# A change to a kernel

A Trainium2 kernel in raw Bass. Each change is traced through the code before it is run; then its result is given, and at the end why.

## The inputs

From the reference program:

~~~python
kernel_name = 'mk_macaron_d2_jaxref_r4_281ae0'
~~~

The reference program's inputs, by name, type and shape:

~~~text
L0_attn_x: float32 [16, 512, 256]
L0_attn_Wqkv: float32 [3, 768, 256]
L0_attn_bqkv: float32 [3, 768]
L0_attn_Wout: float32 [3, 256, 256]
L0_attn_bout: float32 [3, 256]
L0_ffn_W_up: float32 [1024, 256]
L0_ffn_W_down: float32 [256, 1024]
L0_ffn_W_q: float32 [512, 256]
L0_ffn_keys: float32 [4, 64, 2, 64]
L0_ffn_down_embed: float32 [1024, 256]
L0_ffn_up_embed: float32 [1024, 256]
L1_attn_Wq: float32 [256, 256]
L1_attn_Wk: float32 [256, 256]
L1_attn_Wv: float32 [256, 256]
L1_ffn_W_r: float32 [256, 256]
L1_ffn_W_k: float32 [256, 256]
L1_ffn_W_v: float32 [256, 256]
L1_ffn_mu_r: float32 [256]
L1_ffn_mu_k: float32 [256]
~~~

## The kernel

This version passes the check below. Parts that the changes do not touch are left out, as marked.

~~~python
import itertools
from contextlib import ExitStack
import numpy as np
import concourse.bass as bass
from concourse import mybir
from concourse.alu_op_type import AluOpType as ALU
ACT = mybir.ActivationFunctionType
AX = mybir.AxisListType
F32 = mybir.dt.float32
F32R = mybir.dt.float32r
P = 128
B, S, D = 16, 512, 256
N = B * S
DC = D // P
EPS = 1e-5
class Turn:
    def __init__(self, group, step, unroll):
        self.group, self.step, self.unroll = group + step // unroll if step // unroll else group, step % unroll, unroll
# ... lines 19 to 22 left out
    def exists(self, first=0, last=None):
        if not isinstance(self.group, int):
            return True
        n = self.group * self.unroll + self.step
        return n >= first and (last is None or n < last)
    def times(self, per, plus):
        return self.group * (self.unroll * per) + (self.step * per + plus)
    def rows(self, size, offset=0, count=None):
# ... lines 31 to 34 left out
    def mark(self, instruction, name=None):
        assert name is None or name in self.marks
        instruction.then_inc(self.sem, self.inc)
    def wait(self, engine, turn, name=None, alone=False):
        at = self.marks.index(name) + 1 if name else len(self.marks)
        n = len(self.marks) * self.inc
        engine.wait_ge(self.sem, turn.times(n, at * self.inc))
        if alone:
            engine.nop(nofuse=True)
# ... lines 44 to 54 left out
class Memory:
    def __init__(self, nc, ctx, name, sems=None):
        self.nc, self.ctx, self.name, self.sems = nc, ctx, name, ctx if sems is None else sems
    def sbuf(self, name, *shape, dt=F32):
        return self.ctx.enter_context(self.nc.sbuf_tensor(f"{self.name}_{name}", [P, *shape], dt))
    def psum(self, name, *shape):
        return self.ctx.enter_context(self.nc.psum_tensor(f"{self.name}_{name}", [P, *shape], F32))
    def sem(self, name):
        return self.sems.enter_context(self.nc.semaphore(f"{self.name}_{name}"))
    def track(self, name, *marks, inc=1):
        return Track(self.sem(name), *(marks or (name,)), inc=inc)
# ... lines 66 to 72 left out
        self.tiles, self.x_of, self.half = tiles, x_of, half
# ... lines 74 to 103 left out
def slot_wait(e, tracks, t):
    k = len(tracks)
    e.wait_ge(tracks[t.step % k].sem, t.group * (16 * (t.unroll // k)) + 16 * (t.step // k + 1))
def row_tiles(a, t):
    return a[t.rows(S), :].rearrange("(v p) d -> p v d", p=P)
HEADS, KEYS, TOP = 4, 64, 8
# ... lines 110 to 112 left out
V = 2
EC = EXPERTS // P
HALF = EC // 2
def expert_ffn(nc, name, src, dst, w, s_add):
    with ExitStack() as ctx:
# ... lines 118 to 123 left out
        ident, half = m.sbuf("ident", P), m.sbuf("half", 1)
        xt = [m.sbuf(f"xt{k}", V, D) for k in range(8)]
        yt = [m.sbuf(f"yt{k}", V, D) for k in range(2)]
# ... lines 127 to 129 left out
        ex = [m.sbuf(f"ex{k}", V, 2 * HEADS * KEYS) for k in range(2)]
# ... lines 131 to 136 left out
        z, rz = (m.sbuf(k, V, HEADS) for k in ("z", "rz"))
# ... lines 138 to 149 left out
        p_y = m.psum("p_y", V, D)
# ... lines 151 to 158 left out
        t_hT, a_hT, d_hT = m.track("t_hT"), m.track("a_hT"), m.track("d_hT")
        t_sim = m.track("t_sim", "0", "1")
        a_sim, d_neg = m.track("a_sim", "0", "1"), m.track("d_neg", "0", "1")
        a_ex = m.track("a_ex", "0", "1")
# ... lines 163 to 165 left out
        d_rz = m.track("d_rz", "z0", "rz0", "z1", "rz1")
# ... lines 167 to 178 left out
        count, unroll = N // (V * P), 16
        rows = lambda a, t: a[t.rows(V * P), :].rearrange("(v p) d -> p v d", p=P)
        first, end = Turn(0, 0, unroll), Turn(count // unroll - 1, unroll - 1, unroll)
        with nc.Block() as block:
            @block.sync
            def _(sp):
                def load(t):
                    k = t.step % 8
                    sp.dma_start(xt[k][:], rows(src, t)).then_inc(s_ld[k].sem, 16)
                def store(t):
                    k = t.step % 2
                    d_out.wait(sp, t, "1")
                    sp.dma_start(rows(dst, t), yt[k][:]).then_inc(s_st[k].sem, 16)
                load(first)
                sp.dma_start(ident[:], w["ident"]).then_inc(s_id, 16)
# ... lines 194 to 216 left out
            def _(pool):
# ... lines 218 to 223 left out
                def scores(t, v, heads):
                    a_ex.wait(pool, t, str(v))
# ... lines 226 to 239 left out
                def tails(t, v):
                    d_rz.wait(pool, t, f"rz{v}")
# ... lines 242 to 254 left out
                def lower(n):
                    k, t, c = split[n]
                    pool.wait_ge(s_hi, n + 1)
                    pool.tensor_tensor(t[1][:, c, :], raw[n], t[0][:, c, :].bitcast(F32), ALU.subtract).then_inc(s_up, 1)
# ... lines 259 to 303 left out
            def _(pe):
                def turn_h(t):
                    a_h.wait(pe, t)
                    if (t - 1).exists():
                        a_sim.wait(pe, t - 1, "1")
                    for v in range(V):
                        for c in range(DC):
                            last = pe.transpose(p_sim[:, (c * V + v) * P:(c * V + v + 1) * P],
                                                h[:, v, c * P:(c + 1) * P], ident[:])
                    t_hT.mark(last)
                def similar(t, v):
                    if v == 0:
                        a_hT.wait(pe, t)
                        d_hT.wait(pe, t)
# ... lines 318 to 436 left out
            def _(act):
                def normed(t):
# ... lines 439 to 441 left out
                    if (t - 1).exists():
                        t_hT.wait(act, t - 1)
# ... lines 444 to 447 left out
                def turn_h(t):
                    t_hT.wait(act, t)
                    a_hT.mark(act.copy(hT[t.step % 4][0][:].rearrange("p c n -> p (c n)"), p_sim[:]))
# ... lines 451 to 487 left out
                def upper(n):
# ... lines 489 to 546 left out
            def _(dve):
# ... lines 548 to 556 left out
                def maxes(t, v, picks):
                    if picks[0] == 0:
                        a_ex.wait(dve, t, str(v), alone=True)
# ... lines 560 to 582 left out
                def inverse(t, v):
                    d_top.wait(dve, t, f"best{v}")
                    d_rz.mark(dve.tensor_reduce(z[:, v, :], te[:, v, :, 0:TOP], AX.X, ALU.add), f"z{v}")
                    d_rz.wait(dve, t, f"z{v}")
# ... lines 587 to 620 left out
                def lower(n):
                    k, t, c = split[n]
                    dve.wait_ge(s_hi, n + 1)
                    dve.tensor_tensor(t[1][:, c, :], raw[n], t[0][:, c, :].bitcast(F32), ALU.subtract).then_inc(s_lo, 1)
                dve.memset(kt, 0.0).then_inc(s_z, 1)
                dve.memset(half[:], -0.5).then_inc(s_z, 1)
# ... lines 627 to 629 left out
                dve.tensor_tensor(ws[1][:].rearrange("p c n -> p (c n)"), p_dot[:],
                                  ws[0][:].rearrange("p c n -> p (c n)").bitcast(F32), ALU.subtract).then_inc(s_ws, 1)
# ... lines 632 to 684 left out
def channel_mix(nc, sems, name, src, dst, w, prior=None):
    stage = Stage()
    with ExitStack() as ctx:
        m = Memory(nc, ctx, name, sems)
        T, RING = S // P, 5
# ... lines 690 to 697 left out
        mu, rest = m.sbuf("mu", 2, DC), m.sbuf("rest", 2, DC)
        ident, half = m.sbuf("ident", P), m.sbuf("half", 1)
# ... lines 700 to 707 left out
        yt = [m.sbuf(f"yt{k}", T, D) for k in range(2)]
# ... lines 709 to 715 left out
        a_h, t_hT = m.track("a_h"), m.track("t_hT")
# ... lines 717 to 727 left out
        def load_weights(sp):
            sp.dma_start(ident[:], w["ident"]).then_inc(s_id, 16)
# ... lines 730 to 741 left out
        def sync(sp, after=None):
            for n in range(B):
# ... lines 744 to 746 left out
                sp.dma_start(row_tiles(dst, at_(n)), yt[n % 2][:]).then_inc(s_st[n % 2].sem, 16)
# ... lines 748 to 758 left out
        def lower(pool, n, x, mark):
# ... lines 760 to 780 left out
        def turn_h(pe, n):
            if n == 0:
                pe.wait_ge(s_id, 16)
            a_h.wait(pe, at_(n))
            if n:
                d_mix.wait(pe, at_(n - 1))
            elif prior:
                prior.scores_read(pe)
            for v in range(T):
                for c in range(DC):
                    last = pe.transpose(p_tr[:, c, v * P:(v + 1) * P], h[:, v, c * P:(c + 1) * P], ident[:])
            t_hT.mark(last)
# ... lines 793 to 829 left out
        def tensor(pe, after=None):
# ... lines 831 to 852 left out
        def scalar(act):
            def scale(n):
                g_shift.wait(act, at_(n))
                if n:
                    t_hT.wait(act, at_(n - 1))
# ... lines 858 to 861 left out
            def former(n):
                t_hT.wait(act, at_(n))
# ... lines 864 to 869 left out
            def upper(n, x, mark):
# ... lines 871 to 907 left out
        def clear(dve):
            dve.memset(half[:], -0.5).then_inc(s_z, 1)
# ... lines 910 to 916 left out
        def rests(dve):
            dve.wait_ge(s_mu, 32)
            dve.tensor_scalar(rest[:], mu[:], -1.0, 1.0, ALU.mult, ALU.add).then_inc(s_z, 2)
        def weight(dve, n):
            dve.wait_ge(s_hi, n + 1)
            hi, lo = (wk, wr)[n]
            dve.tensor_tensor(lo[:], raw[n][:], hi[:].bitcast(F32), ALU.subtract).then_inc(s_lo, 1)
# ... lines 924 to 957 left out
        def vector(dve, after=None):
# ... lines 959 to 973 left out
    stage.root, stage.ready, stage.turn_h, stage.clear, stage.front, stage.rests = root, ready, turn_h, clear, front, rests
# ... lines 975 to 979 left out
MH, HD = 16, D // 16
SLOT = 32
BR = 2
SEGS = S // P
BRANCH_WEIGHT = float(np.float32(1) / np.float32(3))
def dilated_attention(nc, name, src, dst, w):
    with ExitStack() as ctx:
        m = Memory(nc, ctx, name)
        UR = BR * SEGS
        QUAD = 4
# ... lines 990 to 992 left out
        wq, wk, wv = ([[m.sbuf(f"w{n}{br}{k}", DC, D, dt=F32R) for k in "hl"] for br in range(BR)] for n in "qkv")
        wo = m.sbuf("wo", BR, DC, D)
        bq, bk, bv = (m.sbuf(k, BR, DC) for k in ("bq", "bk", "bv"))
        par, bqs = m.sbuf("par", 2), m.sbuf("bqs", BR, DC)
        spread = m.sbuf("spread", DC, P, dt=F32R)
        bvr = m.sbuf("bvr", BR, DC, P)
        bo, bos = m.sbuf("bo", BR, D), m.sbuf("bos", 3, D)
        ident, half = m.sbuf("ident", P), m.sbuf("half", 1)
        xt = [m.sbuf(f"xt{k}", SEGS, D) for k in range(2)]
        xb = [m.sbuf(f"xb{k}", SEGS, D) for k in range(2)]
        yt = [m.sbuf(f"yt{k}", SEGS, D) for k in range(2)]
        h = m.sbuf("h", SEGS, D)
        hT = [[m.sbuf(f"hT{r}{k}", DC, S, dt=F32R) for k in "hl"] for r in range(2)]
        qT = [[m.sbuf(f"qT{br}{k}", DC, S, dt=F32R) for k in "hl"] for br in range(BR)]
        kz = [[m.sbuf(f"kz{br}{k}", DC, 2, S, dt=F32R) for k in "hl"] for br in range(BR)]
        full = [m.sbuf(f"full{k}", S) for k in range(2)]
        k_hi, k_lo = [m.sbuf(f"k{k}h", S, dt=F32R) for k in range(2)], m.sbuf("kl", S, dt=F32R)
# ... lines 1010 to 1016 stand in the diff
        rep = m.sbuf("rep", DC, P)
        raw = [ex[n // 2][:].rearrange("p i n q -> p (i n q)")[:, n % 2 * BR * DC * D:(n % 2 + 1) * BR * DC * D]
               .rearrange("p (r c d) -> p r c d", r=BR, c=DC) for n in range(3)]
# ... lines 1020 to 1032 stand in the diff
        s_hi, s_lo, s_p = m.sem("s_hi"), m.sem("s_lo"), m.sem("s_p")
        SETUP = 3
        quads = [str(b) for b in range(QUAD)]
        s_ld = [m.track(f"s_ld{k}", inc=16) for k in range(2)]
        s_st = [m.track(f"s_st{k}", inc=16) for k in range(2)]
        norm = Norm(m, SEGS, lambda r: xt[r.step % 2], half)
        g_xb, g_qk, g_kl = m.track("g_xb"), m.track("g_qk"), m.track("g_kl")
        parts = [str(b) for b in range(UR)]
# ... lines 1041 to 1047 stand in the diff
        ur_of = lambda t: t.step % UR
# ... lines 1049 to 1056 stand in the diff
            u, r = ur_of(t), row_of(t)
            return (r + 1, u + UR - EARLY) if u < EARLY else (r + 2, u - EARLY)
        def natural(a, br):
# ... lines 1060 to 1066 left out
        with nc.Block() as block:
            @block.sync
            def _(sp):
# ... lines 1070 to 1072 left out
                sp.dma_start(ident[:], w["ident"]).then_inc(s_id, 16)
# ... lines 1074 to 1078 left out
                for k in range(2):
                    sp.dma_start(rep[k * SLOT:(k + 1) * SLOT], w["spread"]).then_inc(s_w, 16)
                sp.dma_start(bo[:].rearrange("p r d -> p (r d)"),
                             w["abo"].rearrange("(o r) d -> o (r d)", o=1).to_broadcast([P, BR * D])).then_inc(s_w, 16)
                sp.dma_start(wo[:], w["ao"].rearrange("r (c p) d -> p r c d", p=P)).then_inc(s_w, 16)
                def store(r):
                    d_y.wait(sp, r)
                    sp.dma_start(row_tiles(dst, r), yt[r.step % 2][:]).then_inc(s_st[r.step % 2].sem, 16)
                def step(r):
                    if (r + 2).exists(last=rows):
# ... lines 1089 to 1093 left out
                turns(sp, rows, ROWS, step)
                store(last_row)
                for k in range(2):
                    sp.wait_ge(s_st[k].sem, 16 * (rows // 2))
            @block.gpsimd
            def _(pool):
                pool.wait_ge(s_c, 1)
                def biased(r):
                    slot_wait(pool, s_ld, r)
                    if (r - 2).exists():
                        d_y.wait(pool, r - 2)
# ... lines 1105 to 1107 left out
                def scale(r):
                    k = r.step % 2
                    norm.g_ln.wait(pool, r, "rstd", alone=True)
                    if (r - 1).exists():
                        t_hT.wait(pool, r - 1, "7", alone=True)
# ... lines 1113 to 1116 left out
                def split_qk(t):
# ... lines 1118 to 1129 left out
                    for n, part in enumerate((hi, k_lo)):
                        if n:
                            g_kl.wait(pool, k_mark)
                        for e in range(2):
                            last = pool.tensor_tensor(kz[br][n][:, c, e, :], part[:].bitcast(F32),
                                                      par[:, e:e + 1].to_broadcast([P, S]), ALU.mult)
# ... lines 1136 to 1143 left out
                def step(t):
                    u, r = ur_of(t), row_of(t)
                    if u == 2 and (r + 2).exists(last=rows):
                        norm.root(pool, r + 2)
                        scale(r + 2)
                    if u == 7 and (r + 1).exists(last=rows):
# ... lines 1150 to 1154 left out
            def _(pe):
                pe.wait_ge(s_id, 16)
                def turn_h(r, b):
                    norm.d_h.wait(pe, r)
                    v, c = b // DC, b % DC
                    t_hT.mark(pe.transpose(p_h, h[:, v, c * P:(c + 1) * P], ident[:]), str(b))
                def project(t, c):
                    br, j, r = ur_of(t) // SEGS, t.step % SEGS, row_of(t)
                    if c == 0:
                        if br == 0 and j == 0:
                            d_hT.wait(pe, r, "7")
# ... lines 1166 to 1168 left out
                    last = matmul_split(pe, p_pr[:], [a[:, c, i * P:(i + 1) * P] for a in wt],
# ... lines 1170 to 1180 left out
                    t_v.mark(last)
                def scores(t):
                    br, j = ur_of(t) // SEGS, t.step % SEGS
# ... lines 1184 to 1214 stand in the diff
                    a_v.wait(pe, t)
                    if (t - 1).exists():
                        d_o.wait(pe, t - 1)
                    evicted(pe, t)
                    for c in range(DC):
                        for odd in range(2):
                            for b in range(QUAD):
                                lhs = va[br][:, j, QUAD * c + b, 2 * odd:2 * odd + 2, :].rearrange("p a d -> p (a d)")
                                last = pe.matmul(p_o[SLOT * b:SLOT * (b + 1), c, :], lhs, exT[t.step % 2][:, b, 2 * c + odd, :],
                                                 start=odd == 0, stop=odd == 1)
                    t_av.mark(last)
                def repeat(t):
                    d_rzT.wait(pe, t)
                    if (t - 1).exists():
                        a_rep.wait(pe, t - 1)
                    if (t + 1 + SEGS).exists(last=units):
                        a_v.wait(pe, t + 1 + SEGS)
                    for c in range(DC):
# ... lines 1233 to 1242 stand in the diff
                        for c in range(DC):
                            last = pe.matmul(p_last[v], oT[last_row.step % 2][br][:, c, v * P:(v + 1) * P], wo[:, br, c, :],
                                             start=br == c == 0, stop=(br, c) == (BR - 1, DC - 1))
                        t_y.mark(last, str(BR * v + br))
                norm.d_h.wait(pe, first_row)
                for b in range(UR):
                    c, v = b // SEGS, b % SEGS
                    t_hT.mark(pe.transpose(p_s[c][:, v, :], h[:, v, c * P:(c + 1) * P], ident[:]), str(b))
                for j in range(SEGS):
                    pe.wait_ge(s_lo, BR if j < DC else 3 * BR)
                    for c in range(DC):
                        project(first_unit + j, c)
                    pe.wait_ge(s_lo, 2 * BR)
                    value(first_unit + j)
                    if j == 1:
                        norm.d_h.wait(pe, first_row + 1)
                        for b in range(UR - EARLY):
                            v, c = b // DC, b % DC
                            t_hT.mark(pe.transpose(p_s[2 + b // SEGS][:, b % SEGS, :], h[:, v, c * P:(c + 1) * P], ident[:]), str(b))
# ... lines 1262 to 1265 left out
                for br in range(BR):
                    for c in range(DC):
                        last = pe.matmul(p_ox[:, 1, :], bvr[:, br, c, :], wo[:, br, c, :],
                                         start=br == c == 0, stop=(br, c) == (BR - 1, DC - 1))
                last.then_inc(s_b, 1)
                pe.wait_ge(s_c, SETUP)
                d_hT.wait(pe, first_row + 1, str(UR - EARLY - 1))
                def step(t):
                    u, r = ur_of(t), row_of(t)
                    next_row, part = part_of(t)
                    before, ahead = (t - 1).exists(), (t + SEGS).exists(last=units)
                    scores(t)
                    if before:
                        turn_ex(t - 1, 3)
                    if (t + AHEAD).exists(last=units):
                        project(t + AHEAD, 0)
                        project(t + AHEAD, 1)
                    if ahead:
# ... lines 1284 to 1294 stand in the diff
                        pe.wait_ge(s_b, 4)
                    if next_row.exists(last=rows):
                        turn_h(next_row, part)
# ... lines 1298 to 1300 left out
                turn_ex(last_unit, 3)
                d_ex.wait(pe, last_unit, "2")
                d_o.wait(pe, last_unit - 1)
                put_last(0)
                turn_rz(last_unit)
                attend(last_unit)
                repeat(last_unit)
                put_last(1)
                d_o.wait(pe, last_unit)
# ... lines 1310 to 1312 left out
            def _(act):
                def project(t):
# ... lines 1315 to 1319 left out
                    if j >= DC:
                        hi, bias, scale = qT[br][0][:, c, :], bqs[:, br, c:c + 1], HD ** -0.5
                    else:
                        hi, bias, scale = k_hi[t.step % 2][:], bk[:, br, c:c + 1], 1.0
                    for out in (full[t.step % 2][:], hi):
                        last = act.activation(placed(out, br), natural(p_pr[:], br), ACT.Identity, bias=bias, scale=scale)
# ... lines 1326 to 1328 left out
                    t_v.wait(act, t)
                    a_v.mark(act.copy(va[br][:, j, :, 0:4:3, :], p_v.rearrange("p (h two d) -> p h two d", two=2, d=HD)))
                def exps(t, quads):
                    if quads[0] == 0 and (t - 2).exists():
                        t_ex.wait(act, t - 2, "3")
# ... lines 1334 to 1340 stand in the diff
                    t_rep.wait(act, t)
                    if (t - 1).exists():
                        d_o.wait(act, t - 1)
                    a_rep.mark(act.copy(rep[:], p_rep))
                def upper(n):
                    act.wait_ge(s_raw[n], 16)
                    for br in range(BR):
                        act.copy(split[n][1][br][0][:], raw[n][:, br]).then_inc(s_hi, 1)
                upper(0)
                upper(1)
                for c in range(DC):
                    t_hT.wait(act, first_row, str((c + 1) * SEGS - 1))
                    act.copy(hT[0][0][:, c, :].rearrange("p (v n) -> p v n", n=P), p_s[c][:]).then_inc(d_hi.sem, SEGS)
                upper(2)
# ... lines 1355 to 1368 left out
                        project(t + AHEAD)
                turns(act, units, ROWS * UR, step)
                repeat(last_unit)
# ... lines 1372 to 1378 stand in the diff
                def turn_h(r, b):
                    v, c = b // DC, b % DC
                    t_hT.wait(dve, r, str(b))
                    hi, lo = (x[:, c, v * P:(v + 1) * P] for x in hT[r.step % 2])
                    d_hi.mark(dve.tensor_copy(hi, p_h), str(b))
                    d_hi.wait(dve, r, str(b))
# ... lines 1385 to 1412 stand in the diff
                    a_rep.wait(dve, t)
                    to = oT[r.step % 2][br]
                    if br == 0:
                        to = to[:, :, j * P:(j + 1) * P]
                    else:
# ... lines 1418 to 1434 stand in the diff
                    if v == 0:
                        g_xb.wait(dve, r)
                        slot_wait(dve, s_st, r - 2)
                    dve.scalar_tensor_tensor(out=yt[r.step % 2][:, v, :], in0=p_last[v], scalar=BRANCH_WEIGHT,
                                             in1=xb[r.step % 2][:, v, :], op0=ALU.mult, op1=ALU.add).then_inc(d_y.sem, BR)
                def evict(t):
# ... lines 1441 to 1451 stand in the diff
                        put_out(r - 1, u)
                def statistics(r):
# ... lines 1454 to 1466 left out
                def lower(n):
                    dve.wait_ge(s_raw[n], 16)
                    for br in range(BR):
                        dve.wait_ge(s_hi, BR * n + br + 1)
                        dve.tensor_tensor(split[n][1][br][1][:], raw[n][:, br], split[n][1][br][0][:].bitcast(F32),
                                          ALU.subtract).then_inc(s_lo, 1)
                statistics(first_row)
                norm.scale(dve, first_row, h)
                lower(0)
                lower(1)
                dve.wait_ge(s_p, 16 * 4)
                dve.tensor_copy(bvr[:], bv[:].unsqueeze(3).to_broadcast([P, BR, DC, P]))
                dve.tensor_scalar(bqs[:], bq[:], HD ** -0.5, None, ALU.mult).then_inc(s_c, 1)
                for c in range(DC):
                    d_hi.wait(dve, first_row, str((c + 1) * SEGS - 1))
                    hi, lo = (x[:, c, :].rearrange("p (v n) -> p v n", n=P) for x in hT[0])
                    dve.tensor_tensor(lo, p_s[c][:], hi.bitcast(F32), ALU.subtract).then_inc(d_hT.sem, SEGS)
                lower(2)
                statistics(first_row + 1)
                t_hT.wait(dve, first_row, "7")
                norm.scale(dve, first_row + 1, h)
                t_hT.wait(dve, first_row + 1, str(SEGS - 1))
                hi, lo = (x[:, :, 0:2 * P].rearrange("p c (v n) -> p v c n", n=P) for x in hT[1])
                four = p_s[2][:].rearrange("p (v c) n -> p v c n", c=DC)
                dve.tensor_copy(hi, four).then_inc(d_hi.sem, SEGS)
                d_hi.wait(dve, first_row + 1, str(SEGS - 1))
                dve.tensor_tensor(lo, four, hi.bitcast(F32), ALU.subtract).then_inc(d_hT.sem, SEGS)
                for b in range(SEGS, UR - EARLY):
                    v, c = b // DC, b % DC
                    t_hT.wait(dve, first_row + 1, str(b))
                    hi, lo = (x[:, c, v * P:(v + 1) * P] for x in hT[1])
                    d_hi.mark(dve.tensor_copy(hi, p_s[3][:, b - SEGS, :]), str(b))
                    d_hi.wait(dve, first_row + 1, str(b))
                    d_hT.mark(dve.tensor_tensor(lo, p_s[3][:, b - SEGS, :], hi.bitcast(F32), ALU.subtract), str(b))
                dve.wait_ge(s_w, 16 * 4)
                dve.tensor_copy(spread[0:2 * SLOT], rep[0:2 * SLOT])
                dve.tensor_tensor(bos[:, 0, :], bo[:, 0, :], bo[:, 1, :], ALU.add).then_inc(s_b, 1)
                dve.wait_ge(s_b, 2)
                dve.tensor_tensor(bos[:, 1, :], p_ox[:, 1, :], bos[:, 0, :], ALU.add).then_inc(s_b, 1)
                dve.wait_ge(s_b, 3)
                dve.tensor_scalar(bos[:, 2, :], bos[:, 1, :], BRANCH_WEIGHT, None, ALU.mult).then_inc(s_b, 1)
                def step(t):
# ... lines 1509 to 1513 left out
                    maximum(t, 1)
                    if before:
# ... lines 1516 to 1522 stand in the diff
                        means(r + 2)
                    maximum(t, 2)
# ... lines 1525 to 1528 left out
                    if u == 1 and (r + 2).exists(last=rows):
                        half_statistics(r + 2, 1)
                    turned(t, 1)
                    turned(t, 2)
                turns(dve, units, ROWS * UR, step)
                evict(last_unit)
# ... lines 1535 to 1541 stand in the diff
                for v in range(1, SEGS):
                    put_last(v)
UNSEEN = 1e-9
NB = S // P
MASK = 2.0 ** 100
def batch_attention(nc, sems, name, src, dst, w, prior):
    stage = Stage()
    with ExitStack() as ctx:
        m = Memory(nc, ctx, name, sems)
        G, GB = 8, 2
# ... lines 1552 to 1556 left out
        with ExitStack() as early:
# ... lines 1558 to 1561 left out
            qT = [e.sbuf(f"qT{k}", NB - 1, DC, P) for k in range(2)]
# ... lines 1563 to 1568 left out
        yt = [m.sbuf(f"yt{k}", GB, D) for k in range(2)]
        yt += [at[4][:, 4 * k:4 * k + 4].rearrange("p (g x) s -> p g (x s)", g=GB) for k in range(2)]
# ... lines 1571 to 1573 left out
        ident, half = m.sbuf("ident", P), m.sbuf("half", 1)
# ... lines 1575 to 1578 left out
        norm = Norm(m, NB, lambda t: xt[t.step % 3], half)
        p_s = m.psum("p_s", B, P)
        p_o = m.psum("p_o", RING, GB, D)
        raw = [q_blk[:, B - 2 * (n + 1):B - 2 * n].rearrange("p a c s -> p a (c s)") for n in range(3)]
        hT = [(hT_hi[b], hT_lo[b % LATE]) for b in range(B)]
        p_tr, p_q = (p_s[:, 8 * k:8 * k + 8].rearrange("p (c x) s -> p c (x s)", c=DC) for k in range(2))
# ... lines 1585 to 1592 left out
        t_hT, a_hT, d_hT = m.track("t_hT"), m.track("a_hT"), m.track("d_hT")
# ... lines 1594 to 1597 left out
        t_s, d_sub, a_e = (m.track(k, *banks) for k in ("t_s", "d_sub", "a_e"))
# ... lines 1599 to 1602 left out
        t_o, d_y = m.track("t_o"), m.track("d_y")
# ... lines 1604 to 1626 left out
        def open_sync(sp):
            load(sp, 0)
            sp.dma_start(ident[:], w["ident"]).then_inc(s_id, 16)
# ... lines 1630 to 1635 left out
        def sync(sp, after):
# ... lines 1637 to 1641 left out
            for n in range(B):
                a_q.wait(sp, at_(n), "row")
                sp.dma_start(queries[:, :, n].rearrange("p g c s -> p g (c s)"),
                             qT[n % 2][:].rearrange("p g c s -> p g (c s)")).then_inc(s_qs[n % 2].sem, 16)
# ... lines 1646 to 1650 left out
            def queries_for(qb):
                for k in range(4):
                    t_s.wait(sp, at_(last_of[qb + 1]), str(k))
                    sp.dma_start(q_blk[:, 4 * k:4 * k + 4], queries[:, qb, 4 * k:4 * k + 4]).then_inc(s_q[k].sem, 16)
            def put(some):
                for n in some:
                    d_y.wait(sp, at_(n))
                    sp.dma_start(rows_of(dst, n), yt[buffer[n]][:]).then_inc(s_y[buffer[n]], 16)
# ... lines 1659 to 1671 left out
            t_s.wait(sp, at_(last_of[0]))
# ... lines 1673 to 1684 left out
        def turn_h(pe, n):
            norm.d_h.wait(pe, at_(n))
            if n:
                d_hT.wait(pe, at_(n - 1))
            for v in range(NB):
                for c in range(DC):
                    last = pe.transpose(p_tr[:, c, v * P:(v + 1) * P], h[:, v, c * P:(c + 1) * P], ident[:])
            t_hT.mark(last)
# ... lines 1693 to 1697 left out
        def outputs_read(e):
            d_y.wait(e, at_(NB * G - 1))
        def tensor(pe, after):
            def query(n):
                a_hT.wait(pe, at_(n))
                d_hT.wait(pe, at_(n))
# ... lines 1704 to 1766 left out
            def outputs(some):
                for n in some:
# ... lines 1769 to 1774 left out
                    if n >= RING:
                        d_y.wait(pe, at_(n - RING))
# ... lines 1777 to 1814 left out
        def scalar(act):
            def turned(n):
                t_hT.wait(act, at_(n))
# ... lines 1818 to 1831 left out
            for n in range(B):
# ... lines 1833 to 1839 left out
                if n == 0:
# ... lines 1841 to 1843 left out
                    act.copy(one_r[:], ident[:]).then_inc(s_hi, 1)
# ... lines 1845 to 1891 left out
        def scale(dve, n):
            if n:
                t_hT.wait(dve, at_(n - 1))
            norm.scale(dve, at_(n), h)
        def weight(dve, n, ws):
            dve.wait_ge(s_hi, n + 1)
            dve.tensor_tensor(ws[1][:], raw[n], ws[0][:].bitcast(F32), ALU.subtract).then_inc(s_lo, 1)
        def first_row(dve):
            dve.memset(unseen[:], UNSEEN).then_inc(s_z, 1)
            dve.memset(half[:], -0.5).then_inc(s_z, 1)
# ... lines 1902 to 1907 left out
        def vector(dve, after):
# ... lines 1909 to 1920 left out
            def weigh(n):
                a, e = at[n % AT], scr
                t_s.wait(dve, at_(n))
# ... lines 1924 to 1995 left out
def clear_semaphores(nc):
    used = sorted(nc.released_uncleared_semaphores)
    assert set(range(used[0], used[-1] + 1)) <= set(nc.free_semaphores)
    with nc.Block() as block:
        @block.gpsimd
        def _(pool):
            pool.sem_clear(range(used[0], used[-1] + 1))
def mix_and_attend(nc, src, dst, w):
    with ExitStack() as sems:
# ... lines 2005 to 2008 left out
        with nc.Block() as block:
            @block.sync
            def _(sp):
# ... lines 2012 to 2016 left out
            def _(pool):
# ... lines 2018 to 2022 left out
            def _(pe):
# ... lines 2024 to 2028 left out
            def _(act):
# ... lines 2030 to 2033 left out
            def _(dve):
# ... lines 2035 to 2086 left out
~~~

## The check

Each version is built for the chip and then run in the instruction-level simulator with its race detector on. The run must end, and the outputs must be finite and agree with the reference within bounds. A version can fail by a data race, a semaphore race, a deadlock, NaN or inf, wrong values, a read of memory that it has not written, or a refusal by the build. The simulator fills memory that was never written with NaN and refuses most reads of bytes that still belong to an earlier tile.

## Change 1, to the kernel above

~~~diff
--- before.py
+++ after.py
@@ -1010,7 +1010,7 @@
         va = [m.sbuf(f"va{br}", SEGS, MH // 2, 4, HD) for br in range(BR)]
         mneg = m.sbuf("mneg", QUAD, QUAD)
         z = [m.sbuf(f"z{k}", QUAD, QUAD) for k in range(2)]
-        rz, rz_hl = m.sbuf("rz", MH), m.sbuf("rz_hl", 2 * SLOT)
+        rz = m.sbuf("rz", 2, SLOT)
         rzT = m.sbuf("rzT", P, dt=F32R)
         ex = [m.sbuf(f"ex{k}", QUAD, QUAD, P) for k in range(2)]
         exT = [m.sbuf(f"exT{k}", QUAD, QUAD, P) for k in range(2)]
@@ -1020,13 +1020,17 @@
         split = (("ak", wk), ("av", wv), ("aq", wq))
         oT = [[m.sbuf(f"oT{r}{br}", DC, S) for br in range(BR)] for r in range(2)]
         p_s = [m.psum(f"p_s{i}", QUAD, P) for i in range(QUAD)]
-        p_t, p_pr = m.psum("p_t", QUAD, P), m.psum("p_pr", 512)
-        p_e = [*p_s[0:QUAD - 1], p_t]
+        p_spare, p_pr = m.psum("p_t", QUAD, P), m.psum("p_pr", 512)
+        p_unit = [(*p_s, p_spare)]
+        for _ in range(1, B * BR * SEGS):
+            s0, s1, s2, s3, spare = p_unit[-1]
+            p_unit.append((spare, s0, s2, s1, s3))
+        scored = lambda t: p_unit[t.group * t.unroll + t.step][0:QUAD]
+        turned_to = lambda t: [p_unit[t.group * t.unroll + t.step][k] for k in (4, 0, 1, 3)]
         p_vr, p_ox = m.psum("p_vr", 2, D), m.psum("p_ox", 2, D)
         p_v, p_rep = p_vr[:, 0, :], p_vr[:, 1, :].rearrange("p (c n) -> p c n", c=DC)
         p_o = p_ox[:, 0, :].rearrange("p (c n) -> p c n", c=DC)
-        p_last = [p_s[v][:, 0:2, :].rearrange("p n k -> p (n k)") for v in range(SEGS)]
-        p_y, p_h = p_ox[:, 1, :], p_t[:, 1, :]
+        p_y, p_h = p_ox[:, 1, 0:P], p_ox[:, 1, P:2 * P]
         s_w, s_id, s_c, s_b = m.sem("s_w"), m.sem("s_id"), m.sem("s_c"), m.sem("s_b")
         rows, units = B, B * UR
         s_raw = [m.sem(f"s_raw{n}") for n in range(3)]
@@ -1041,7 +1045,7 @@
         t_hT, d_hi, d_hT = (m.track(k, *parts) for k in ("t_hT", "d_hi", "d_hT"))
         t_qk, a_qk, t_v, a_v = (m.track(k) for k in ("t_qk", "a_qk", "t_v", "a_v"))
         t_s, d_max, a_ex, t_ex, d_ex = (m.track(k, *quads) for k in ("t_s", "d_max", "a_ex", "t_ex", "d_ex"))
-        d_rz, t_rz, d_rzT = m.track("d_rz", "whole", "upper", "lower"), m.track("t_rz"), m.track("d_rzT")
+        d_rz, t_rz, d_rzT = m.track("d_rz"), m.track("t_rz"), m.track("d_rzT", "upper", "lower")
         t_av, t_rep, a_rep, d_o = (m.track(k) for k in ("t_av", "t_rep", "a_rep", "d_o"))
         t_y, d_y = m.track("t_y", *parts), m.track("d_y", *parts)
         row_of = lambda t: Turn(t.group, t.step // UR, ROWS)
@@ -1049,8 +1053,12 @@
         first_unit, first_row = Turn(0, 0, ROWS * UR), Turn(0, 0, ROWS)
         last_unit = Turn(units // (ROWS * UR) - 1, ROWS * UR - 1, ROWS * UR)
         last_row = Turn(rows // ROWS - 1, ROWS - 1, ROWS)
+        p_last = [p_unit[-1][k][:, 0:2, :].rearrange("p n k -> p (n k)") for k in (4, 0, 1, 2)]
         def evicted(e, t):
             u, r = ur_of(t), row_of(t)
+            next_row, part = part_of(t)
+            if next_row.exists(last=rows):
+                d_hT.wait(e, next_row, str(part))
             if (r - 1).exists():
                 d_y.wait(e, r - 1, str(u))
         def part_of(t):
@@ -1184,31 +1192,26 @@
                     if j == 0:
                         g_qk.wait(pe, t + (SEGS - 1))
                     if (t - 1).exists():
-                        a_ex.wait(pe, t - 1, "3")
                         d_ex.wait(pe, t - 1, "2")
                     for c in range(DC):
                         for n, (q, k) in enumerate(((0, 1), (1, 0), (0, 0))):
                             for i in range(QUAD):
                                 lanes = slice(i * SLOT, (i + 1) * SLOT)
-                                mm = pe.matmul(p_s[i][:, 2 * c:2 * c + 2, :], qT[br][q][lanes, c, j * P:(j + 1) * P],
+                                mm = pe.matmul(scored(t)[i][:, 2 * c:2 * c + 2, :], qT[br][q][lanes, c, j * P:(j + 1) * P],
                                                kz[br][k][lanes, c, :, j * P:(j + 1) * P], start=n == 0, stop=n == 2)
                                 if (c, n) == (DC - 1, 2):
                                     t_s.mark(mm, str(i))
                 def turn_ex(t, i):
                     a_ex.wait(pe, t, str(i))
-                    if i == QUAD - 1:
-                        if (t - 1).exists():
-                            d_rzT.wait(pe, t - 1)
-                        next_row, part = part_of(t)
-                        if next_row.exists(last=rows):
-                            d_hT.wait(pe, next_row, str(part))
+                    if i == 0 and (t - 1).exists():
+                        d_rzT.wait(pe, t - 1)
                     for n in range(QUAD):
-                        last = pe.transpose(p_e[i][:, n, :], ex[t.step % 2][:, i, n, :], ident[:])
+                        last = pe.transpose(turned_to(t)[i][:, n, :], ex[t.step % 2][:, i, n, :], ident[:])
                     t_ex.mark(last, str(i))
                 def turn_rz(t):
                     d_rz.wait(pe, t)
                     d_ex.wait(pe, t, "3")
-                    t_rz.mark(pe.transpose(p_t[0:2 * SLOT, 0, :], rz_hl[:], ident[:]))
+                    t_rz.mark(pe.transpose(turned_to(t)[3][0:2 * SLOT, 0, :], rz[:].rearrange("p k n -> p (k n)"), ident[:]))
                 def attend(t):
                     br, j = ur_of(t) // SEGS, t.step % SEGS
                     d_ex.wait(pe, t, "3")
@@ -1233,10 +1236,11 @@
                         last = pe.matmul(p_rep[:, c, :], spread[0:2 * SLOT, c, :], rzT[0:2 * SLOT, :], start=True, stop=True)
                     t_rep.mark(last)
                 def put_out(r, b):
-                    v, br = b // BR, b % BR
-                    for c in range(DC):
-                        last = pe.matmul(p_y, oT[r.step % 2][br][:, c, v * P:(v + 1) * P], wo[:, br, c, :],
-                                         start=c == 0, stop=c == DC - 1)
+                    v, k = b // 2, b % 2
+                    for br in range(BR):
+                        for c in range(DC):
+                            last = pe.matmul(p_y, oT[r.step % 2][br][:, c, v * P:(v + 1) * P], wo[:, br, c, k * P:(k + 1) * P],
+                                             start=br == c == 0, stop=(br, c) == (BR - 1, DC - 1))
                     t_y.mark(last, str(b))
                 def put_last(v):
                     for br in range(BR):
@@ -1284,11 +1288,11 @@
                         if (t - 2).exists():
                             a_rep.wait(pe, t - 2)
                         value(t + SEGS)
-                    turn_ex(t, 0)
                     if before:
                         turn_rz(t - 1)
                         attend(t - 1)
                         repeat(t - 1)
+                    turn_ex(t, 0)
                     turn_ex(t, 1)
                     turn_ex(t, 2)
                     if not before:
@@ -1334,7 +1338,7 @@
                     for i in quads:
                         d_max.wait(act, t, str(i))
                         for n in range(QUAD):
-                            last = act.activation(ex[t.step % 2][:, i, n, :], p_s[i][:, n, :], ACT.Exp,
+                            last = act.activation(ex[t.step % 2][:, i, n, :], scored(t)[i][:, n, :], ACT.Exp,
                                                   bias=mneg[:, i, n:n + 1], accum_out=z[t.step % 2][:, i, n:n + 1])
                         a_ex.mark(last, str(i))
                 def repeat(t):
@@ -1372,7 +1376,7 @@
             @block.vector
             def _(dve):
                 dve.memset(half[:], -0.5).then_inc(s_c, 1)
-                dve.memset(rz_hl[:], 0.0)
+                dve.memset(rz[:], 0.0)
                 for br in range(BR):
                     last = dve.memset(va[br][:, :, :, 1:3, :], 0.0)
                 last.then_inc(s_c, 1)
@@ -1385,28 +1389,27 @@
                     d_hT.mark(dve.tensor_tensor(lo, p_h, hi.bitcast(F32), ALU.subtract), str(b))
                 def maximum(t, i):
                     t_s.wait(dve, t, str(i))
-                    d_max.mark(dve.tensor_reduce(mneg[:, i, :], p_s[i][:], AX.X, ALU.max, negate=True), str(i))
+                    d_max.mark(dve.tensor_reduce(mneg[:, i, :], scored(t)[i][:], AX.X, ALU.max, negate=True), str(i))
                 def turned(t, i):
                     t_ex.wait(dve, t, str(i))
                     if i == 0 and (t - 2).exists():
                         t_av.wait(dve, t - 2)
-                    d_ex.mark(dve.tensor_copy(exT[t.step % 2][:, i, :, :], p_e[i][:]), str(i))
+                    d_ex.mark(dve.tensor_copy(exT[t.step % 2][:, i, :, :], turned_to(t)[i][:]), str(i))
                 def inverse(t):
                     a_ex.wait(dve, t, "3")
                     if (t - 1).exists():
                         t_rz.wait(dve, t - 1)
-                    d_rz.mark(dve.reciprocal(rz[:], z[t.step % 2][:].rearrange("p i n -> p (i n)")), "whole")
-                def rest(t):
-                    d_rz.wait(dve, t, "whole")
-                    upper = rz_hl[:, 0:MH]
-                    d_rz.mark(dve.tensor_copy(upper.bitcast(F32R), rz[:]), "upper")
-                    d_rz.wait(dve, t, "upper")
-                    d_rz.mark(dve.tensor_tensor(rz_hl[:, SLOT:SLOT + MH], rz[:], upper, ALU.subtract), "lower")
+                    sums = z[t.step % 2][:].rearrange("p i n -> p (i n)").unsqueeze(1).to_broadcast([P, 2, MH])
+                    d_rz.mark(dve.reciprocal(rz[:, :, 0:MH], sums))
                 def turned_rz(t):
                     t_rz.wait(dve, t)
                     if (t - 1).exists():
                         t_rep.wait(dve, t - 1)
-                    d_rzT.mark(dve.tensor_copy(rzT[0:2 * SLOT, :], p_t[0:2 * SLOT, 0, :]))
+                    both, rest = slice(0, 2 * SLOT), slice(SLOT, 2 * SLOT)
+                    d_rzT.mark(dve.tensor_copy(rzT[both, :], turned_to(t)[3][both, 0, :]), "upper")
+                    d_rzT.wait(dve, t, "upper")
+                    d_rzT.mark(dve.tensor_tensor(rzT[rest, :], turned_to(t)[3][rest, 0, :], rzT[rest, :].bitcast(F32),
+                                                 ALU.subtract), "lower")
                 def divide(t):
                     br, j = ur_of(t) // SEGS, t.step % SEGS
                     r = row_of(t)
@@ -1418,17 +1421,14 @@
                         to = to[:].rearrange("p c (k two) -> p c two k", two=2)[:, :, j // 2, (j % 2) * P:(j % 2 + 1) * P]
                     d_o.mark(dve.tensor_tensor(to, p_o, rep[:], ALU.mult))
                 def put_out(r, b):
-                    v, br = b // BR, b % BR
+                    v, cols = b // 2, slice(b % 2 * P, (b % 2 + 1) * P)
                     t_y.wait(dve, r, str(b))
                     if b == 0:
                         g_xb.wait(dve, r)
                         if (r - 2).exists():
                             slot_wait(dve, s_st, r - 2)
-                    if br:
-                        d_y.wait(dve, r, str(b - 1))
-                    rest = (yt if br else xb)[r.step % 2][:, v, :]
-                    d_y.mark(dve.scalar_tensor_tensor(out=yt[r.step % 2][:, v, :], in0=p_y, scalar=BRANCH_WEIGHT,
-                                                      in1=rest, op0=ALU.mult, op1=ALU.add), str(b))
+                    d_y.mark(dve.scalar_tensor_tensor(out=yt[r.step % 2][:, v, cols], in0=p_y, scalar=BRANCH_WEIGHT,
+                                                      in1=xb[r.step % 2][:, v, cols], op0=ALU.mult, op1=ALU.add), str(b))
                 def put_last(v):
                     r = last_row
                     t_y.wait(dve, r, str(BR * v + BR - 1))
@@ -1441,11 +1441,13 @@
                     u, r = ur_of(t), row_of(t)
                     next_row, part = part_of(t)
                     if next_row.exists(last=rows):
-                        turn_h(next_row, part)
+                        t_hT.wait(dve, next_row, str(part))
                     if (r - 1).exists():
                         t_y.wait(dve, r - 1, str(u))
                     if (t - 1).exists():
                         divide(t - 1)
+                    if next_row.exists(last=rows):
+                        turn_h(next_row, part)
                 def evict_rest(t):
                     u, r = ur_of(t), row_of(t)
                     if (r - 1).exists():
@@ -1516,7 +1518,6 @@
                         evict_rest(t - 1)
                         inverse(t - 1)
                         turned(t - 1, 3)
-                        rest(t - 1)
                     if u == 1 and (r + 2).exists(last=rows):
                         half_statistics(r + 2, 0)
                     if u == 2 and (r + 2).exists(last=rows):
@@ -1535,7 +1536,6 @@
                 evict_rest(last_unit)
                 inverse(last_unit)
                 turned(last_unit, 3)
-                rest(last_unit)
                 put_last(0)
                 turned_rz(last_unit)
                 divide(last_unit)
~~~

### Trace

1. Hunks in diff order.
- `rz` and `rz_hl` become one `rz` of [P, 2, 32].
- `p_unit` rotates five PSUM banks. `p_y` and `p_h` become two 128-column pieces of the second half of bank `p_ox`.
- `d_rz` has one mark; `d_rzT` has two.
- `p_last` takes entries 4, 0, 1, 2 of the last tuple. `evicted` gains a `d_hT` wait.
- `scores` drops its wait on `a_ex` "3". `turn_ex` moves the `d_rzT` wait to i == 0 and drops `d_hT`. `turn_rz` targets `turned_to(t)[3]`.
- `put_out` (PE and DVE) goes by column half, with both branches in one group. `turn_ex(t, 0)` moves behind `repeat(t - 1)`.
- ACT and DVE use `scored` and `turned_to`. `rest` goes, and `turned_rz` makes the high/low split.
- `evict` waits `t_hT` first and calls `turn_h` last.

2. Rotation. Unit 0 is (s0, s1, s2, s3, spare). Unit 1 is (spare, s0, s2, s1, s3), unit 2 is (s3, spare, s2, s0, s1), and unit 4 equals unit 0. The 128 entries match `units` = 16·8, so index 127 exists. No bank is added: five before, five now.

3. Does `scores(t)` overwrite a live bank? Unit 1 writes spare, s0, s2, s1. In unit 0, spare held turn 0, s0 turn 1, s1 turn 2, and s2 only scores 2. The wait `d_ex.wait(pe, t - 1, "2")` covers the three copies. Copy 2 follows `t_ex` "2", which follows `a_ex` "2", so the exponentials of s2 are done. Bank s3 is not scored by unit 1, so dropping `a_ex` "3" leaves the banks safe.

4. What else did the `a_ex` "3" wait protect? `mneg[:, 3, :]`, read by `exps(t - 1)` for quad 3 and rewritten by `maximum(t, 3)`. On DVE, `inverse(t - 1)` starts with `a_ex.wait(dve, t, "3")` for t - 1 and stands before `maximum(t, 2)`. The call for quad 3 is in omitted lines; quads 0 to 2 are covered by step 3. If quad 3 follows quad 2, the `inverse` wait closes this.

5. Turns in one unit. Turn 0 goes to spare, which is s3 of t - 1 and last holds the `rz` transpose; `d_rzT.wait(pe, t - 1)` asks for both marks, so both DVE reads are over. Turn 1 goes to s0 after `a_ex` "1", turn 2 to s1 after "2", turn 3 to s3 after "3"; each bank's exponentials have finished. `turn_rz` rewrites s3 only after `d_ex` "3".

6. Can the moved wait deadlock? PE in step t now runs `turn_rz(t - 1)`, `attend(t - 1)`, `repeat(t - 1)`, then `turn_ex(t, 0)`. `repeat` already needs `d_rzT(t - 1)`, so DVE must reach `turned_rz(t - 1)` before `turned(t, 0)`. Those two calls are in the omitted lines after `maximum(t, 2)`, so their order is not printed. The printed `inverse(t - 1)` and `turned(t - 1, 3)`, which feed `turn_rz`, do come before them. If `turned(t, 0)` came first, DVE would wait on `t_ex` and PE on `d_rzT`. Nothing printed shows that order; this stays the residual risk.

7. Bank `p_ox` now holds `p_o`, `p_y` and `p_h`. The Trainium skill's PSUM page says an engine reading a bank while TensorE writes the same bank and quadrant raises a collision, even at disjoint columns. PE order is `attend(t - 1)`, then `turn_h` for part t and, in omitted lines, the output matmul. DVE `evict(t)` waits `t_hT` for that part and `t_y` u before `divide(t - 1)`, so its three reads start after all three writes. The next write, `attend(t)`, waits `d_o(t - 1)`, then in `evicted` `d_hT` of part t and `d_y` u. Both directions close.

8. First trip: `attend` does not run in step 0, so what orders `turn_h` after the setup read of `p_ox[:, 1, :]`? `pe.wait_ge(s_b, 4)`: one increment from PE and three from DVE, the reading add among them. Closed. The `d_hT` wait for part 0 is met by `evict(0)`, while `attend(0)` comes in PE step 1; `evict` itself needs only PE work of its own step and earlier `a_rep`.

9. Accumulation in the shared bank. `put_out` runs four matmuls in a row with start only at br == c == 0. Each `attend` pair is closed before other starts in its own 32-partition quadrant. By the PSUM page a start clears bits, not data, so the finished `p_o` survives.

10. Does `put_out(r - 1, 0)` read branch 1 too early? At u = 0, `divide` of the previous row's unit 7 is still to come. In branch 1, unit 7 has j = 3 and writes odd tokens 257 to 511. Chunk v = 0 is tokens 0 to 127, written by j = 0 and j = 2. Unit 6 is j = 2; `attend(t - 1)` at u = 0 waits `d_o(t - 2)`, exactly unit 6. Chunk v = 2 is read only at u = 4, long after unit 7. The early read is complete.

11. Output side. b = 0..7 gives v = 0,0,1,1,2,2,3,3 and alternating halves, so `yt` is covered once, with no read of `yt`. `xb` is now read at b = 7 too; `biased` waits the whole `d_y(r - 2)` before replacing it. One PSUM input per DVE operation, shapes [128, 128].

12. Reciprocal. `sums` is [P, 2, 16] with a zero step, and the output is [P, 2, 16]. The memset fills columns 16 to 31 of both halves with zero, so the 64-column transpose reads no NaN. Overwriting `rz` waits `t_rz(t - 1)`.

13. `turned_rz` rounds rows 0 to 63 into `rzT`, waits "upper", then makes rows 32 to 63 the value minus its rounding. The two inputs are in PSUM and SBUF, both starting at partition 32. `spread` holds the same table in both slots, so high plus low add up as before. `repeat` waits for the second mark, and `t_rep(t - 1)` guards the overwrite.

14. Tail. `put_last` uses spare, s0, s1, s2 of unit 127 after `d_ex` "2"; s3 stays for turn 3 and `turn_rz`. `d_y` receives 4·2 = 8 as before.

15. `p_unit[t.group * t.unroll + t.step]` needs an integer group. `turns` and `ROWS` are omitted, so this is unproved; a runtime group would be refused by the list.

16. Weighing: no printed line fails. The riskiest access is DVE reading `p_ox` beside PE writes, closed by the `t_hT` wait at the head of `evict` and the `d_hT` wait in `evicted`. Doubt rests on two hidden orders and the hidden loop form. The forecast is a pass.

Verdict before the run: it passes the check (chance of passing: 77 in 100).

### Result

The version passed the check.

## Why change 1 passed

A near version failed with a data race:

~~~text
PsumBankConflict: PSUM bank conflict (core 0): Activation READ(a1_p_s0) and the earlier DVE READ(a1_p_s0) both use PSUM bank 0, partitions 0-31, and nothing orders them: the earlier instruction is DVE instruction #2517 and engine Activation is only synchronized with DVE instructions through #2516.
Prior Instruction I-31296 : DVE TensorReduce out=[dt.float32@a1_mneg_set+2:[[16, 128], [1, 2]]] in=[dt.float32@a1_p_s0_set+256:[[512, 128], [128, 2], [1, 128]]] op=AluOpType.max axis=AxisListType.X negate=True  update:S[a1_d_max]++1
[cut]
~~~

From that version to this one (the hunks that bear on the fault; 11 others are left out):

~~~diff
--- before.py
+++ after.py
@@ -1041,6 +1045,5 @@
         t_hT, d_hi, d_hT = (m.track(k, *parts) for k in ("t_hT", "d_hi", "d_hT"))
         t_qk, a_qk, t_v, a_v = (m.track(k) for k in ("t_qk", "a_qk", "t_v", "a_v"))
-        t_s, a_ex, t_ex, d_ex = (m.track(k, *quads) for k in ("t_s", "a_ex", "t_ex", "d_ex"))
-        d_max = m.track("d_max", "half", *quads)
+        t_s, d_max, a_ex, t_ex, d_ex = (m.track(k, *quads) for k in ("t_s", "d_max", "a_ex", "t_ex", "d_ex"))
         d_rz, t_rz, d_rzT = m.track("d_rz"), m.track("t_rz"), m.track("d_rzT", "upper", "lower")
         t_av, t_rep, a_rep, d_o = (m.track(k) for k in ("t_av", "t_rep", "a_rep", "d_o"))
@@ -1334,9 +1337,7 @@
                         t_ex.wait(act, t - 2, "3")
                     for i in quads:
-                        d_max.wait(act, t, str(i) if i else "half")
+                        d_max.wait(act, t, str(i))
                         for n in range(QUAD):
-                            if (i, n) == (0, 2):
-                                d_max.wait(act, t, "0")
-                            last = act.activation(ex[t.step % 2][:, i, n, :], p_s[i][:, n, :], ACT.Exp,
+                            last = act.activation(ex[t.step % 2][:, i, n, :], scored(t)[i][:, n, :], ACT.Exp,
                                                   bias=mneg[:, i, n:n + 1], accum_out=z[t.step % 2][:, i, n:n + 1])
                         a_ex.mark(last, str(i))
@@ -1389,14 +1390,10 @@
                 def maximum(t, i):
                     t_s.wait(dve, t, str(i))
-                    if i == 0:
-                        d_max.mark(dve.tensor_reduce(mneg[:, 0, 0:2], p_s[0][:, 0:2, :], AX.X, ALU.max, negate=True), "half")
-                        d_max.mark(dve.tensor_reduce(mneg[:, 0, 2:4], p_s[0][:, 2:4, :], AX.X, ALU.max, negate=True), "0")
-                        return
-                    d_max.mark(dve.tensor_reduce(mneg[:, i, :], p_s[i][:], AX.X, ALU.max, negate=True), str(i))
+                    d_max.mark(dve.tensor_reduce(mneg[:, i, :], scored(t)[i][:], AX.X, ALU.max, negate=True), str(i))
                 def turned(t, i):
                     t_ex.wait(dve, t, str(i))
                     if i == 0 and (t - 2).exists():
                         t_av.wait(dve, t - 2)
-                    d_ex.mark(dve.tensor_copy(exT[t.step % 2][:, i, :, :], p_e[i][:]), str(i))
+                    d_ex.mark(dve.tensor_copy(exT[t.step % 2][:, i, :, :], turned_to(t)[i][:]), str(i))
                 def inverse(t):
                     a_ex.wait(dve, t, "3")
~~~

The place that could most easily have broken is the hand-over of a score bank from DVE to Activation. `maximum` reduces `scored(t)[i][:]`, all four blocks of one bank, in a single `tensor_reduce`, and marks `d_max` only with it. `exps` runs `d_max.wait(act, t, str(i))` before its first activation on that bank, so the engines never read it together.

The near version split quad 0. A "half" mark followed the reduce of `p_s[0][:, 0:2, :]`, and Activation began on that mark while DVE reduced `p_s[0][:, 2:4, :]`. The message names that second reduce: input at offset 256, output `mneg` at +2, DVE instruction #2517, with Activation synchronized only through #2516. The columns are disjoint but the bank is one.

The deciding rule is in the message and on the Trainium skill's PSUM page, which agree: two engines on one bank and quadrant collide, reads against reads included. The kernel before change 1 has the same whole-bank reduce and wait; the change only swaps the bank operand on both sides through `scored(t)`.

The new sharing of `p_ox` holds likewise: `evict` waits `t_hT` and `t_y` before `divide`, and `evicted` waits `d_hT` and `d_y` before the next `attend`.

The trace in hindsight. Steps 3, 5 and 7 carried the forecast: bank reuse under the rotation and the ordering of `p_ox`. The trace has a gap: it never tested DVE's `maximum` against Activation's `exps` on one score bank, the pair in the near message, and never quoted `d_max.wait(act, t, str(i))`. Step 4 rested on the omitted call for quad 3, step 6 on the omitted order of `turned_rz(t - 1)` and `turned(t, 0)`, step 7 on the omitted place of the output matmul, and step 15 on the omitted `turns` and `ROWS`. The pass settles step 6's deadlock doubt and step 15's index doubt for this build and simulation; the chip was not run.

To carry over. When a change reassigns PSUM banks or splits a reduction into pieces with their own marks, check for every bank that the second engine waits for the first engine's last access to the whole bank, even where both only read and the columns differ.
